# A change to a kernel

A Trainium2 kernel in Tile. Each change is traced through the code before it is run; then its result is given, and at the end why.

## The inputs

From the reference program:

~~~python
kernel_name = 'mk_decoder_preln_d1_seqx_r8_d90bc3'
~~~

The reference program's inputs, by name, type and shape:

~~~text
x: float32 [64, 64, 128]
ctx_1024: float32 [64, 64, 128]
L0_attn_W_DQ: float32 [128, 32]
L0_attn_b_DQ: float32 [32]
L0_attn_W_UQ: float32 [32, 1024]
L0_attn_b_UQ: float32 [1024]
L0_attn_W_DKV: float32 [128, 32]
L0_attn_b_DKV: float32 [32]
L0_attn_W_UK: float32 [32, 1024]
L0_attn_b_UK: float32 [1024]
L0_attn_W_UV: float32 [32, 1024]
L0_attn_b_UV: float32 [1024]
L0_attn_W_QR: float32 [32, 256]
L0_attn_b_QR: float32 [256]
L0_attn_W_KR: float32 [128, 32]
L0_attn_b_KR: float32 [32]
L0_attn_W_O: float32 [1024, 128]
L0_attn_b_O: float32 [128]
L0_xattn_Wg: float32 [128, 8]
L0_xattn_bg: float32 [8]
L0_xattn_W1: float32 [8, 128, 512]
L0_xattn_b1: float32 [8, 512]
L0_xattn_W2: float32 [8, 512, 128]
L0_xattn_b2: float32 [8, 128]
L0_ffn_gate_w: float32 [32, 128]
L0_ffn_gate_bias: float32 [32]
L0_ffn_w_gate: float32 [32, 64, 128]
L0_ffn_w_up: float32 [32, 64, 128]
L0_ffn_w_down: float32 [32, 128, 64]
L0_ffn_sh_gate: float32 [128, 128]
L0_ffn_sh_up: float32 [128, 128]
L0_ffn_sh_down: float32 [128, 128]
~~~

## The kernel

This version passes the check below. Parts that the changes do not touch are left out, as marked.

~~~python
import math
from contextlib import ExitStack
import concourse.bass as bass
import concourse.tile as tile
from concourse import mybir
from concourse.masks import make_identity
from concourse._compat import with_exitstack
F32 = mybir.dt.float32
F32R = mybir.dt.float32r
BF16 = mybir.dt.bfloat16
I32 = mybir.dt.int32
U32 = mybir.dt.uint32
DRAM = bass.MemoryType.DRAM
AF = mybir.ActivationFunctionType
ALU = mybir.AluOpType
AX = mybir.AxisListType
PSUM = bass.MemoryType.PSUM
P = 128
D = 128
B, S = 64, 64
TOK = B * S
TB = 512
NBLK = TOK // TB
NB = TB // S
NT = TB // P
NTT = TOK // P
H = 8
NQ = H // 2
DC = 32
DK = DC + 1
KA = DC + 2 * DK
HG = 3
NG = (H + HG - 1) // HG
EX = 8
TOPK = 2
XT = 512
XC = XT // P
NX = (TOPK * TOK + EX * (XT - 1)) // XT
FC = 4
ER = 32
NCH = ER // 2
GR = 8
EPS = 1e-5
NEVER = -3.0e38
@with_exitstack
def decoder_kernel(ctx: ExitStack, tc: tile.TileContext, a: dict, out: bass.AP):
    nc = tc.nc
    wp = ctx.enter_context(tc.tile_pool(name="weights", bufs=1))
    sm = ctx.enter_context(tc.tile_pool(name="small", bufs=1))
    dram = ctx.enter_context(tc.tile_pool(name="dram", bufs=1, space=DRAM))
    def load(pool, name, shape, src=None, eng=None):
        t = pool.tile(shape, F32, tag=name, name=name)
        (eng or nc.sync).dma_start(out=t, in_=a[name] if src is None else src)
        return t
    def in_tiles(ap, blk):
        return ap[blk * TB : (blk + 1) * TB, :].rearrange("(n p) d -> p n d", p=P)
    xs = wp.tile([P, NTT, D], F32, tag="xs", name="xs")
    def xblk(blk):
        return xs[:, blk * NT : (blk + 1) * NT, :]
    nc.sync.dma_start(out=xblk(0), in_=in_tiles(a["x"], 0))
    ident = wp.tile([P, P], F32, tag="ident", name="ident")
    make_identity(nc, ident)
    neg_half = wp.tile([P, NT], F32, tag="neg_half", name="neg_half")
    nc.gpsimd.memset(neg_half, -0.5)
    def per_row(ap, shape):
        return ap.unsqueeze(ap.ndim).to_broadcast(shape)
    def pair(pool, name, shape):
        return [pool.tile(shape, F32R, tag=name + x, name=name + x) for x in "hl"]
    def split(hi, lo, src, hi_eng=None, lo_eng=None):
        if hi_eng is nc.vector:
            nc.vector.tensor_copy(hi, src)
        else:
            nc.scalar.copy(hi, src)
        (lo_eng or nc.vector).tensor_tensor(lo, src, hi, ALU.subtract)
    def mm3(out, w, x, start, stop):
        nc.tensor.matmul(out, lhsT=w[0], rhs=x[0], start=start, stop=False)
        nc.tensor.matmul(out, lhsT=w[0], rhs=x[1], start=False, stop=False)
        nc.tensor.matmul(out, lhsT=w[1], rhs=x[0], start=False, stop=stop)
    def moments(x):
        nt = x.shape[1]
        stats = sm.tile([P, NT, 6], F32, tag="stats", name="stats", bufs=2)
        mv = sm.tile([P, NT, 2], F32, tag="mv", name="mv", bufs=3)
        for n in range(nt):
            nc.vector.bn_stats(stats[:, n, :], x[:, n, :])
            nc.vector.bn_aggr(mv[:, n, :], stats[:, n, :])
        ve = sm.tile([P, NT], F32, tag="ve", name="ve", bufs=2)
        nc.vector.tensor_scalar(ve[:, 0:nt], mv[:, 0:nt, 1], EPS, None, ALU.add)
        rstd = sm.tile([P, NT], F32, tag="rstd", name="rstd", bufs=3)
        nc.gpsimd.tensor_tensor(rstd[:, 0:nt], ve[:, 0:nt], neg_half[:, 0:nt], ALU.pow)
        return mv, rstd
    def scaled(x, mv, rstd, pool, tag, bufs):
        xn = pool.tile([P, x.shape[1], D], F32, tag=tag, name=tag, bufs=bufs)
        for n in range(x.shape[1]):
            nc.vector.tensor_scalar(xn[:, n, :], x[:, n, :], mv[:, n, 0:1], rstd[:, n : n + 1], ALU.subtract, ALU.mult)
        return xn
    def scaled_act(x, mv, rstd, pool, tag, bufs):
        n = x.shape[1]
        off = sm.tile([P, NT], F32, tag="off", name="off", bufs=2)
        nc.vector.scalar_tensor_tensor(off[:, 0:n], mv[:, 0:n, 0], -1.0, rstd[:, 0:n], ALU.mult, ALU.mult)
        xn = pool.tile([P, n, D], F32, tag=tag, name=tag, bufs=bufs)
        for i in range(n):
            nc.scalar.activation(
                xn[:, i, :], x[:, i, :], AF.Identity, bias=off[:, i : i + 1], scale=rstd[:, i : i + 1]
            )
        return xn
    def transposed(src, ps, tag, cols=NT):
        pt = ps.tile([D, cols * P], F32, tag=tag, name="pt")
        for n in range(cols):
            nc.tensor.transpose(pt[:, n * P : (n + 1) * P], src[:, n, :], ident)
        return pt
    def transposed_back(yT, ps, tag, cols=NT):
        pt = ps.tile([P, cols, D], F32, tag=tag, name="pt")
        for n in range(cols):
            nc.tensor.transpose(pt[:, n, :], yT[:, n * P : (n + 1) * P], ident)
        return pt
    def drain(g):
        for _ in g:
            pass
    def together(main, n_main, side, n_side):
        done = 0
        for i, _ in enumerate(main):
            while side is not None and done < (i + 1) * n_side / n_main:
                if next(side, "end") == "end":
                    side = None
                done += 1
        if side is not None:
            drain(side)
    slots = dram.tile([NX * XT, D], F32, tag="slots", name="slots")
    results = dram.tile([NX * XT, D], F32, tag="results", name="results")
    slot = [wp.tile([P, NTT], U32, tag=f"slot{k}", name=f"slot{k}") for k in range(TOPK)]
    weight = [wp.tile([P, NTT], F32, tag=f"weight{k}", name=f"weight{k}") for k in range(TOPK)]
    expert = wp.tile([P, NX], I32, tag="expert", name="expert")
    tri = wp.tile([P, EX * EX], F32, tag="tri", name="tri")
    ctx_a = ExitStack()
    wa = ctx_a.enter_context(tc.tile_pool(name="attn_w", bufs=1))
    aa = ctx_a.enter_context(tc.tile_pool(name="attn_a", bufs=2))
    ps = ctx_a.enter_context(tc.tile_pool(name="ps_attn", bufs=1, space=PSUM))
    rt = ctx_a.enter_context(tc.tile_pool(name="route", bufs=1))
    ctx_p = ExitStack()
    prep = ctx_p.enter_context(tc.tile_pool(name="prep", bufs=1))
    w_qk = load(prep, "w_qk", [P, H * (KA + DC + 1)])
    w_in = load(wa, "w_in", [P, KA + P + 2])
    w_cq, w_z = w_in[:, 0:KA], w_in[:, KA : KA + P]
    b_cq, b_z = (w_in[:, KA + P + i : KA + P + i + 1] for i in range(2))
    w_uq = w_qk[:, 0 : H * KA].rearrange("p (h c) -> p h c", c=KA)
    w_uk = w_qk[:, H * KA : H * (KA + DC)].rearrange("p (h c) -> p h c", c=DC)
    b_uk = w_qk[:, H * (KA + DC) :]
    m = prep.tile([P, H, KA], F32, tag="m_f", name="m_f")
    for r in (DC, 3 * DC):
        nc.sync.dma_start(out=m[r : r + DC], in_=a["w_qr"])
    nc.sync.dma_start(out=xblk(1), in_=in_tiles(a["x"], 1))
    own = load(prep, "own", [HG * DK, HG])
    w_vo = prep.tile([P, H * (S + D + 1)], F32, tag="w_vo", name="w_vo")
    w_uv = w_vo[:, 0 : H * S].rearrange("p (h c) -> p h c", c=S)
    w_o = w_vo[:, H * S : H * (S + D)].rearrange("p (h c) -> p h c", c=D)
    b_uv = w_vo[:, H * (S + D) :]
    b_o = load(prep, "b_o", [1, D])
    wg = load(rt, "wg", [D, EX])
    bg = load(rt, "bg", [EX, 1])
    m_hl = pair(wa, "m", [P, H, DK])
    ms_hl = pair(prep, "ms", [P, H, KA])
    vo = wa.tile([S + 1, NQ, D], F32, tag="vo", name="vo")
    b_k = wa.tile([HG * DK, NG], F32, tag="b_k", name="b_k")
    bs_k = prep.tile([KA, H], F32, tag="bs_k", name="bs_k")
    CTX = 4
    def context(blk):
        t = rt.tile([D, TB], F32, tag="ctx", name="ctx", bufs=CTX)
        nc.sync.dma_start(out=t, in_=a["ctxT"][:, blk * TB : (blk + 1) * TB])
        return t
    ctxs = {b: context(b) for b in range(CTX)}
    nc.sync.dma_start(out=w_vo, in_=a["w_vo"])
    def groups():
        return [(g, HG * g, min(HG, H - HG * g)) for g in range(NG)]
    UB = 2
    units = [[0], [1]] + [[b, b + 1] for b in range(2, NBLK, UB)]
    kz2 = [wa.tile([KA, H, UB * NB, S], F32R, tag="kz0", name="kz0")]
    cq2 = [wa.tile([KA, UB * NB, 2, S], F32R, tag=f"cq{k}", name=f"cq{k}") for k in range(2)]
    zb2 = [wa.tile([P, UB * NB, 2, DC], F32, tag=f"zb{k}", name=f"zb{k}") for k in range(2)]
    az3 = [wa.tile([S + 1, NQ, P], F32, tag=f"az{k}", name=f"az{k}") for k in range(3)]
    def blank(k, eng):
        eng.memset(cq2[k].bitcast(F32)[:, :, 1, :], 0.0)
        eng.memset(zb2[k], 0.0)
    def place(blk):
        return (0 if blk < 2 else blk // UB % 2), blk % UB * NB
    def seqs(blk):
        return slice(place(blk)[1], place(blk)[1] + NB)
    SL = 5
    agenda = {}
    def plan(at, fn, *args):
        agenda.setdefault(at, []).append((fn, args))
    def prepare_scores():
        for i in range(2):
            hs = slice(i * H // 2, (i + 1) * H // 2)
            pm = ps.tile([DC, H // 2, KA], F32, tag="a", name="pm", bufs=2)
            for h in range(H // 2):
                g = i * H // 2 + h
                nc.tensor.matmul(pm[:, h, :], lhsT=w_uk[:, g, :], rhs=w_uq[:, g, :], start=True, stop=True)
            nc.vector.tensor_copy(m[0:DC, hs], pm)
            nc.scalar.copy(m[2 * DC : 3 * DC, hs], pm)
        pb = ps.tile([KA, H], F32, tag="e", name="pbs")
        for h in range(H):
            nc.tensor.matmul(pb[:, h : h + 1], lhsT=w_uq[:, h, :], rhs=b_uk[:, h : h + 1], start=True, stop=True)
        nc.vector.tensor_copy(bs_k, pb)
    def prepare_packed():
        once = slice(DC, DC + DK)
        for t, ts in zip(m_hl, ms_hl):
            nc.gpsimd.tensor_copy(t, ts[:, :, once])
        pb = ps.tile([HG * DK, NG, HG], F32, tag="e", name="pb")
        for g, h, n in groups():
            nc.tensor.matmul(
                pb[0 : n * DK, g, 0:n], lhsT=w1q[:, h : h + n, :].rearrange("p h c -> p (h c)"),
                rhs=b_uk[:, h : h + n], start=True, stop=True,
            )
        for g, h, n in groups():
            t = prep.tile([HG * DK, HG], F32, tag="b_own", name="b_own", bufs=NG)
            nc.vector.tensor_tensor(t[0 : n * DK, 0:n], pb[0 : n * DK, g, 0:n], own[0 : n * DK, 0:n], ALU.mult)
            nc.vector.tensor_reduce(b_k[0 : n * DK, g : g + 1], t[0 : n * DK, 0:n], AX.X, ALU.add)
    def prepare_values():
        pv = ps.tile([S, NQ, D], F32, tag="a", name="pv", bufs=2)
        for q in range(NQ):
            for j in range(2):
                h = 2 * q + j
                nc.tensor.matmul(pv[:, q, :], lhsT=w_uv[:, h, :], rhs=w_o[:, h, :], start=j == 0, stop=j == 1)
        nc.scalar.copy(vo[0:S], pv)
    def prepare_offset():
        pb = ps.tile([1, D], F32, tag="e", name="pbx")
        for h in range(H):
            nc.tensor.matmul(pb, lhsT=b_uv[:, h : h + 1], rhs=w_o[:, h, :], start=h == 0, stop=h == H - 1)
        nc.vector.tensor_tensor(vo[S : S + 1, 0, :], pb, b_o, ALU.add)
    lns, xTs, zs, held, done = {}, {}, {}, {}, {('k', 0)}
    def ln_moments(blk, part):
        if part == 0:
            lns[blk] = [
                sm.tile(s, F32, tag=n, name=n, bufs=3)
                for n, s in (("l_stats", [P, NT, 6]), ("l_mv", [P, NT, 2]), ("l_rstd", [P, NT]), ("l_off", [P, NT]))
            ]
        stats, mv, rstd, off = lns[blk]
        if part < 2:
            for n in range(2 * part, 2 * part + 2):
                nc.vector.bn_stats(stats[:, n, :], xblk(blk)[:, n, :])
        elif part == 2:
            for n in range(NT):
                nc.vector.bn_aggr(mv[:, n, :], stats[:, n, :])
            nc.vector.tensor_scalar(rstd, mv[:, :, 1], EPS, None, ALU.add)
            nc.gpsimd.tensor_tensor(rstd, rstd, neg_half, ALU.pow)
        else:
            nc.vector.scalar_tensor_tensor(off, mv[:, :, 0], -1.0, rstd, ALU.mult, ALU.mult)
    def ln_scale(blk, part):
        if part == 0:
            held["xn", blk] = aa.tile([P, NT, D], F32, tag="xn", name="xn", bufs=2)
        _, _, rstd, off = lns[blk]
        for n in range(2 * part, 2 * part + 2):
            nc.scalar.activation(
                held["xn", blk][:, n, :], xblk(blk)[:, n, :], AF.Identity, bias=off[:, n : n + 1],
                scale=rstd[:, n : n + 1],
            )
    def x_turned(blk, part):
        if part == 0:
            held["x", blk] = transposed_in(held.pop(("xn", blk)))
        elif part == 1:
            xTs[blk] = aa.tile([D, TB], F32, tag="xT", name="xT", bufs=2)
            nc.scalar.copy(xTs[blk], held.pop(("x", blk)))
    def transposed_in(xn):
        pt = ps.tile([D, TB], F32, tag="a", name="pt", bufs=2)
        for n in range(NT):
            nc.tensor.transpose(pt[:, n * P : (n + 1) * P], xn[:, n, :], ident)
        return pt
    def queries(blk, part):
        cq = cq2[place(blk)[0]][:, seqs(blk), 0, :]
        if part == 0:
            pq = held["q", blk] = ps.tile([KA, NB, S], F32, tag="a", name="pq", bufs=2)
            nc.tensor.matmul(pq.rearrange("p b t -> p (b t)"), lhsT=w_cq, rhs=xTs[blk], start=True, stop=True)
        elif part == 1:
            nc.scalar.activation(cq, held["q", blk], AF.Identity, bias=b_cq[0:KA])
        else:
            pq = held.pop(("q", blk))
            done.add(('q', blk))
            nc.vector.scalar_tensor_tensor(cq[0:DC], pq[0:DC], b_cq[0:DC], cq[0:DC], ALU.add, ALU.subtract)
    def z_unit(blk):
        return blk // UB if blk > 1 else -blk
    def latents(blk, part):
        unit = z_unit(blk)
        if part == 0:
            if unit not in zs:
                zs[unit] = aa.tile([P, UB, TB], F32R, tag="z", name="z", bufs=2)
            pz = held["z", blk] = ps.tile([P, TB], F32, tag="a", name="pz", bufs=2)
            nc.tensor.matmul(pz, lhsT=w_z, rhs=xTs[blk], start=True, stop=True)
        z = zs[unit][:, blk % UB]
        if part == 1:
            nc.scalar.activation(z, held["z", blk], AF.Identity, bias=b_z)
        elif part == 2:
            pz = held.pop(("z", blk))
            nc.vector.scalar_tensor_tensor(z[S:P], pz[S:P], b_z[S:P], z[S:P], ALU.add, ALU.subtract)
    def head_keys(h, part):
        kz = kz2[0][:, h, seqs(0), :]
        if part == 0:
            pk = held["k", h] = ps.tile([KA, NB, S], F32, tag=("b", "c")[h % 2], name="pks", bufs=2 - h % 2)
            o, z = pk.rearrange("p b t -> p (b t)"), zs[0]
            nc.tensor.matmul(o, lhsT=ms_hl[0][:, h, :], rhs=z[:, 0], start=True, stop=False)
            nc.tensor.matmul(o, lhsT=ms_hl[1][0:S, h, :], rhs=z[0:S, 0], start=False, stop=True)
        elif part == 1:
            nc.scalar.activation(kz, held["k", h], AF.Identity, bias=bs_k[:, h : h + 1])
        else:
            pk = held.pop(("k", h))
            r = slice(2 * DC, KA - 1)
            nc.vector.scalar_tensor_tensor(kz[r], pk[r], bs_k[r, h : h + 1], kz[r], ALU.add, ALU.subtract)
    def group_keys(u, g, i, part):
        h0, hn = HG * g, min(HG, H - HG * g)
        unit, rows, b = units[u], hn * DK, b_k[0 : hn * DK, g : g + 1]
        if part == 0:
            if i == 0:
                held["kk", u, g] = [
                    aa.tile([HG * DK, UB, TB], F32R, tag=f"kk{x}", name=f"kk{x}", bufs=2) for x in "hl"
                ]
            pk = held["pk", u, g, i] = ps.tile([HG * DK, TB], F32, tag="a", name="pk", bufs=2)
            w = [t[:, h0 : h0 + hn, :].rearrange("p h c -> p (h c)") for t in m_hl]
            z = zs[z_unit(unit[0])][:, unit[i] % UB]
            nc.tensor.matmul(pk[0:rows], lhsT=w[0], rhs=z, start=True, stop=False)
            nc.tensor.matmul(pk[0:rows], lhsT=w[1][0:S], rhs=z[0:S], start=False, stop=True)
        elif part == 1:
            nc.scalar.activation(
                held["kk", u, g][0][0:rows, i], held["pk", u, g, i][0:rows], AF.Identity, bias=b
            )
        else:
            pk, kk = held.pop(("pk", u, g, i)), held["kk", u, g]
            nc.vector.scalar_tensor_tensor(kk[1][0:rows, i], pk[0:rows], b, kk[0][0:rows, i], ALU.add, ALU.subtract)
            if i == len(unit) - 1:
                n, kz = len(unit), kz2[place(unit[0])[0]]
                all_seqs = slice(seqs(unit[0]).start, seqs(unit[-1]).stop)
                d = [dram.tile([HG * DK, UB * TB], F32, tag=f"kd{x}", name=f"kd{x}", bufs=3) for x in "hl"]
                for x, t in zip(d, kk):
                    nc.sync.dma_start(
                        out=x[0:rows, 0 : n * TB], in_=t[0:rows, 0:n].rearrange("c i t -> c (i t)").bitcast(F32)
                    )
                for r0, width, x in ((0, DC, d[0]), (DC, DK, d[0]), (DC + DK, DK, d[1])):
                    nc.sync.dma_start(
                        out=kz[r0 : r0 + width, h0 : h0 + hn, all_seqs, :].rearrange("c h b t -> c h (b t)").bitcast(F32),
                        in_=x[0:rows, 0 : n * TB].rearrange("(h c) t -> c h t", c=DK)[0:width],
                    )
                held.pop(("kk", u, g))
                if g == NG - 1:
                    done.update(('k', b) for b in unit)
    def block_values(blk, part):
        k, s0 = place(blk)
        if part == 0:
            pv = held["v", blk] = ps.tile([P, NT, DC], F32, tag="e", name="pv")
            z = zs[z_unit(blk)][:, blk % UB]
            for t in range(NT):
                nc.tensor.matmul(pv[:, t, :], lhsT=z[:, t * P : (t + 1) * P], rhs=whole, start=True, stop=True)
        else:
            o = part - 1
            for j in range(2):
                nc.scalar.copy(
                    zb2[k][j * S : (j + 1) * S, s0 + o : s0 + NB : 2, j, :], held["v", blk][o * S : (o + 1) * S]
                )
            if o:
                held.pop(("v", blk))
                done.add(('v', blk))
    scale = 1.0 / math.sqrt(D + DC)
    prs, ats, atTs, pus, pos, pts = {}, {}, {}, {}, {}, {}
    def tile_place(t):
        k, s0 = place(t // NT)
        return k, s0 + t % NT * 2
    def scores(t):
        k, s0 = tile_place(t)
        assert {('q', t // NT), ('k', t // NT)} <= done, (t, done)
        prs[t] = ps.tile([P, H, S], F32, tag="b", name="pr", bufs=2)
        for i in range(2):
            nc.tensor.matmul(
                prs[t], lhsT=cq2[k].rearrange("p b k t -> p (b k t)")[:, (2 * s0 + i) * S : (2 * s0 + i + 2) * S],
                rhs=kz2[k][:, :, s0 + i, :], start=i == 0, stop=i == 1,
            )
    mxs, dens = {}, {}
    def largest(t):
        mxs[t] = sm.tile([P, H], F32, tag="amx", name="amx", bufs=2)
        nc.vector.tensor_reduce(mxs[t], prs[t], AX.X, ALU.max)
    def relative(t):
        shape = [P, H, S]
        ats[t] = aa.tile(shape, F32, tag="at", name="at", bufs=4)
        nc.vector.tensor_tensor(ats[t], prs.pop(t), per_row(mxs.pop(t), shape), ALU.subtract)
    def exponent(t):
        nc.scalar.activation(ats[t], ats[t], AF.Exp, scale=scale)
    def total(t):
        dens[t] = sm.tile([P, H], F32, tag="aden", name="aden", bufs=2)
        nc.vector.tensor_reduce(dens[t], ats[t], AX.X, ALU.add)
    def divided(t):
        nc.vector.reciprocal(dens[t], dens[t])
        nc.gpsimd.tensor_tensor(ats[t], ats[t], per_row(dens.pop(t), [P, H, S]), ALU.mult)
    def turned(t):
        pts[t] = ps.tile([P, NQ, P], F32, tag="c", name="pt_at")
        at = ats.pop(t)
        for q in range(NQ):
            nc.tensor.transpose(pts[t][:, q, :], at[:, 2 * q : 2 * q + 2, :].rearrange("p h t -> p (h t)"), ident)
    def turned_copy(t):
        atTs[t] = aa.tile([P, NQ, P], F32, tag="atT", name="atT")
        nc.scalar.copy(atTs[t], pts.pop(t))
    def values(t):
        k, s0 = tile_place(t)
        assert ('v', t // NT) in done, t
        pu = pus[t] = ps.tile([S, NQ, P], F32, tag="u", name="pu")
        atT = atTs.pop(t)
        for i in range(2):
            r = slice(i * S, (i + 1) * S)
            nc.tensor.matmul(
                pu[:, :, r], lhsT=zb2[k][:, s0 + i].rearrange("p j c -> p (j c)"), rhs=atT[:, :, r],
                start=True, stop=True,
            )
    def values_copy(t):
        nc.scalar.copy(az3[t % 3][0:S], pus.pop(t))
    def added(t):
        az = az3[t % 3]
        pos[t] = ps.tile([P, D], F32, tag="d", name="po")
        for q in range(NQ):
            r = slice(0, S + 1 if q == 0 else S)
            nc.tensor.matmul(pos[t], lhsT=az[r, q, :], rhs=vo[r, q, :], start=q == 0, stop=q == NQ - 1)
    def summed(t):
        nc.vector.tensor_tensor(xs[:, t, :], pos.pop(t), xs[:, t, :], ALU.add)
    two, rows, todo, sent = {}, {}, [], []
    def two_group(t):
        return (t, 1) if t >= NTT - NT else (t // NT * NT, NT)
    def two_stats(t):
        g, n = two_group(t)
        if g == t:
            two[g] = [
                sm.tile(s, F32, tag=k, name=k, bufs=4)
                for k, s in (("t_mv", [P, NT, 2]), ("t_rstd", [P, NT]), ("t_off", [P, NT]))
            ]
            rows[g] = aa.tile([P, n, D], F32, tag=f"xo{n}", name="xo", bufs=4)
        stats = sm.tile([P, 6], F32, tag="t_stats", name="t_stats", bufs=2)
        nc.vector.bn_stats(stats, xs[:, t, :])
        nc.vector.bn_aggr(two[g][0][:, t - g, :], stats)
    def two_scale(g, n, part):
        mv, rstd, off = two[g]
        if part == 0:
            nc.vector.tensor_scalar(rstd[:, 0:n], mv[:, 0:n, 1], EPS, None, ALU.add)
            nc.gpsimd.tensor_tensor(rstd[:, 0:n], rstd[:, 0:n], neg_half[:, 0:n], ALU.pow)
        elif part == 1:
            nc.vector.scalar_tensor_tensor(off[:, 0:n], mv[:, 0:n, 0], -1.0, rstd[:, 0:n], ALU.mult, ALU.mult)
        else:
            i = part - 2
            nc.scalar.activation(
# ... lines 442 to 444 left out
    def send(g, i):
        for k in range(TOPK):
            d = nc.gpsimd.indirect_dma_start(
                out=slots[:, :], out_offset=bass.IndirectOffsetOnAxis(ap=slot[k][:, g + i : g + i + 1], axis=0),
                in_=rows[g][:, i, :], in_offset=None,
            )
            for j in sent:
                tc.declare_no_dep(d.ins, j.ins, reason="every slot is written once")
            sent.append(d)
    shape8 = [P, NTT, EX]
    def rt_tile(name, shape, dtype=F32):
        return rt.tile(shape, dtype, tag=name, name=name)
# ... lines 457 to 459 left out
    def routing_constants():
        nc.gpsimd.memset(ones_b, 1.0)
        nc.gpsimd.memset(tri_b, 1.0)
        nc.gpsimd.affine_select(
            out=tri_b, in_=tri_b, compare_op=ALU.is_gt, fill=0.0, base=0, pattern=[[1, P]], channel_multiplier=-1
        )
        nc.gpsimd.iota(count, [[1, 32]], channel_multiplier=0, allow_small_or_imprecise_dtypes=True)
        nc.gpsimd.memset(zero, 0.0)
    lgT = rt_tile("lgT", [EX, TOK // 2])
    def logits(blk, part):
        if part == 0:
            pl = held["l", blk] = ps.tile([EX, TB], F32, tag="d", name="pl")
            nc.tensor.matmul(pl, lhsT=wg, rhs=ctxs.pop(blk), start=True, stop=True)
            if blk + CTX < NBLK:
                ctxs[blk + CTX] = context(blk + CTX)
        elif part == 1:
            at = blk % 4 * TB
            nc.scalar.activation(lgT[:, at : at + TB], held.pop(("l", blk)), AF.Identity, bias=bg)
    def logits_turned(half):
        pl = ps.tile([P, NTT // 2, EX], F32, tag="e", name="plT")
        for n in range(NTT // 2):
            nc.tensor.transpose(pl[:, n, :], lgT[:, n * P : (n + 1) * P], ident[0:EX, 0:EX])
        nc.vector.tensor_copy(lg[:, half * NTT // 2 : (half + 1) * NTT // 2], pl)
    def best(blk):
        for n in range(blk * NT, (blk + 1) * NT):
            nc.vector.max(top[:, n, :], lg[:, n, :])
        for n in range(blk * NT, (blk + 1) * NT):
            nc.vector.max_index(idx[:, n, :], top[:, n, :], lg[:, n, :])
    def routing():
# ... lines 489 to 502 left out
        pp = ps.tile(shape8, F32, tag="e", name="pp")
        nc.tensor.matmul(
            pp.rearrange("p n e -> p (n e)"), lhsT=tri_b, rhs=mask.rearrange("p n e -> p (n e)"),
            start=True, stop=False,
        )
        for s in range(1, NTT):
# ... lines 509 to 515 left out
        nc.vector.tensor_copy(mine_b, mine)
        pos = rt_tile("pos", shape8)
        nc.vector.tensor_copy(pos, pp)
        yield
        pn = ps.tile([P, EX], F32, tag="e", name="pn")
        nc.tensor.matmul(pn, lhsT=ones_b, rhs=mine_b, start=True, stop=True)
        square = [P, EX, EX]
        full = rt_tile("full", [P, EX])
# ... lines 524 to 528 left out
        tiles = rt_tile("tiles", [P, EX])
# ... lines 530 to 540 left out
        nc.vector.tensor_scalar(base, base, float(XT), None, ALU.mult)
        nc.vector.tensor_tensor(pos, pos, base.unsqueeze(1).to_broadcast(shape8), ALU.add)
        yield
        for k in range(TOPK):
            nc.vector.tensor_tensor(one[k], one[k], pos, ALU.mult)
            nc.vector.tensor_reduce(best2[:, k, :], one[k], AX.X, ALU.add)
            nc.vector.tensor_copy(slot[k], best2[:, k, :])
# ... lines 548 to 556 left out
    def blank_slots(i):
        nc.sync.dma_start(
            out=slots[i * XT : (i + 1) * XT, :].rearrange("(p r) d -> p r d", p=P),
            in_=zero.unsqueeze(1).to_broadcast([P, XC, D]),
        )
    MANUAL = {mybir.EngineType.PE, mybir.EngineType.DVE, mybir.EngineType.Activation}
    manual = tc.manual_schedule(engines=MANUAL)
    manual.__enter__()
    idle = wp.tile([P, TB], BF16, tag="idle", name="idle")
    nc.vector.memset(idle, 0.0)
    warm = ps.tile([P, TB], F32, tag="b", name="warm", bufs=2)
    for i in range(12):
        nc.tensor.matmul(warm, lhsT=idle[:, 0:P], rhs=idle, start=True, stop=True)
    tiny = sm.tile([P, 1], F32, tag="tiny", name="tiny")
    nc.scalar.activation(tiny, neg_half[:, 0:1], AF.Exp)
    blank(0, nc.vector)
    for i in range(3):
        ln_moments(0, i)
    whole = wa.tile([P, DC], F32R, tag="whole", name="whole")
    nc.gpsimd.tensor_tensor(whole, ident[:, 0:DC], ident[:, S : S + DC], ALU.add)
    blank(1, nc.gpsimd)
    for k in range(3):
        nc.gpsimd.memset(az3[k][S : S + 1, 0, :], 1.0)
    routing_constants()
    ln_moments(0, 3)
    for i in range(2):
        ln_scale(0, i)
    prepare_scores()
    for i in range(2):
        x_turned(0, i)
    latents(0, 0)
    latents(0, 1)
    split(*ms_hl, m, hi_eng=nc.vector)
    latents(0, 2)
    jobs = [(queries, 0)] + [(head_keys, h) for h in range(H)]
    jobs[3:3] = [(logits, 0)]
    jobs[5:5] = [(logits, 1)]
    jobs[7:7] = [(x_turned, 1)]
    jobs[9:9] = [(logits, 2)]
    jobs[11:11] = [(latents, 1)]
# ... lines 597 to 603 left out
            ln_moments(1, i)
        if 4 <= i < 6:
            ln_scale(1, i - 4)
    scores(0)
    for i in range(3):
        block_values(0, i)
    w1q = prep.tile([P, H, DK], F32, tag="w1q", name="w1q")
    nc.gpsimd.tensor_copy(w1q, w_uq[:, :, DC : DC + DK])
    prepare_packed()
    prepare_values()
    prepare_offset()
    logits_turned(0)
    nc.sync.dma_start(out=tri, in_=a["tri"].partition_broadcast(P))
    nc.sync.dma_start(out=xs[:, 2 * NT : 4 * NT, :], in_=a["x"][2 * TB : 4 * TB, :].rearrange("(n p) d -> p n d", p=P))
    def job(at, fn, *args):
        plan(at, fn, *args, 0)
        plan(at + 1, fn, *args, 1)
        plan(at + 3, fn, *args, 2)
    def plan_ln(at, blk):
        for i in range(4):
            plan(at + (0, 1, 2, 4)[i], ln_moments, blk, i)
        for i in range(2):
            plan(at + 6 + i, ln_scale, blk, i)
    def plan_values(at, blk):
        for i in range(3):
            plan(at + i, block_values, blk, i)
    def plan_unit(u, at):
        unit = units[u]
        for g in range(NG):
            for i in range(len(unit)):
                job(at, group_keys, u, g, i)
                at += STEP
        for b in unit:
            job(at, queries, b)
            plan_values(at + 1, b)
            at += STEP
        return at
    def plan_start(at, unit):
        for i, b in enumerate(unit):
            plan_ln(at - 9 + 4 * i, b)
        for fn in (x_turned, latents):
            for b in unit:
                job(at, fn, b)
                at += STEP
        return at
    STEP = 2
    at = max(plan_unit(1, 0), 8)
    for i, b in enumerate(units[2]):
        plan_ln(2 * i, b)
    plan(at - 2, lambda: nc.sync.dma_start(out=xs[:, 4 * NT :, :], in_=a["x"][4 * TB :, :].rearrange("(n p) d -> p n d", p=P)))
    for fn in (x_turned, latents):
        for b in units[2]:
            job(at, fn, b)
            at += STEP
    for u in range(2, len(units)):
        at = max(at + 1, units[u - 1][0] * NT * SL + 1 if u > 2 else 0)
        at = plan_unit(u, at)
        if u + 1 < len(units):
            at = max(at + 2, units[u - 1][0] * NT * SL + 20)
            at = plan_start(at, units[u + 1])
    for b in range(4, NBLK):
        job(1 + 2 * (b - 4), logits, b)
    def route():
        logits_turned(1)
        yield
        for b in range(NBLK):
            best(b)
            yield
        yield from routing()
    for i in range(NX):
        plan(2 + i // 2, blank_slots, i)
    routes = route()
    routed = False
    def each(fn, t):
        if 0 <= t < NTT:
            fn(t)
    def now(at):
        nonlocal routed
        for fn, args in agenda.pop(at, ()):
            fn(*args)
        if not routed and at >= ROUTE and not any(k[0] == "v" for k in held):
            routed = next(routes, "end") == "end"
    ROUTE = 11
    SENDS = 2
    t = 0
    while t < NTT + 5 or agenda:
        assert not agenda or min(agenda) >= SL * t, min(agenda)
        if t == 3:
            ctx_p.close()
            stg = ctx_a.enter_context(tc.tile_pool(name="staged", bufs=1))
            kz2.append(stg.tile([KA, H, UB * NB, S], F32R, tag="kz1", name="kz1"))
# ... lines 695 to 711 left out
        if 0 <= t - 5 < NTT:
            g, n = two_group(t - 5)
            if t - 5 == g + n - 1:
                for i, at in enumerate((4, 7, *range(8, 8 + n))):
                    plan(SL * t + at, two_scale, g, n, i)
        now(SL * t + 4)
        if routed:
# ... lines 719 to 726 left out
    wf = ctx.enter_context(tc.tile_pool(name="ffn_w", bufs=1))
    f_gate, f_up = (pair(wf, n, [D, NCH + 1, P]) for n in ("f_gate", "f_up"))
    f_down = pair(wf, "f_down", [P, NCH + 1, D])
    gate_w = pair(wf, "gate_w", [D, ER])
    gate_b = load(wf, "gate_b", [P, ER], a["gate_b"].partition_broadcast(P))
    ctx_x = ExitStack()
    xa = ctx_x.enter_context(tc.tile_pool(name="expert_a", bufs=2))
    ps = ctx_x.enter_context(tc.tile_pool(name="ps_expert", bufs=2, space=PSUM))
    def ffn_weights():
        def one(pr, at, src):
            st = xa.tile([P, 512], F32, tag="st", name="st")
            if src.ndim == 2:
                v = st[:, 0 : src.shape[-1]]
            else:
                v = st[:, 0 : src.shape[-1] * src.shape[-2]].rearrange("p (c d) -> p c d", d=src.shape[-1])
            nc.sync.dma_start(out=v, in_=src)
            split(at(pr[0]), at(pr[1]), v)
        one(gate_w, lambda t: t, a["gate_w"])
        yield
        for k in [NCH, *range(0, NCH, 4)]:
            s = slice(k, k + (1 if k == NCH else 4))
            for pr, n in ((f_gate, "f_gate"), (f_up, "f_up"), (f_down, "f_down")):
                one(pr, lambda t: t[:, s, :], a[n][:, s, :])
                yield
    def fetch(i):
        e = nc.sync.value_load(expert[0:1, i : i + 1], min_val=0, max_val=EX - 1)
        st = xa.tile([P, 2, FC * P], F32, tag="ws", name="ws")
        nc.sync.dma_start(out=st[:, 0, :], in_=a["w1"][bass.ds(e, 1)].rearrange("o p f -> (o p) f"))
        nc.sync.dma_start(
            out=st[:, 1, :].rearrange("p (c d) -> p c d", d=D),
            in_=a["w2"][bass.ds(e, 1)].rearrange("o (c p) d -> p (o c) d", p=P),
        )
        w = xa.tile([P, 2, 2, FC * P], F32R, tag="w", name="w", bufs=3)
        split(w[:, 0], w[:, 1], st, hi_eng=nc.vector, lo_eng=nc.gpsimd)
        b = xa.tile([P, FC + 1], F32, tag="b", name="b", bufs=3)
        nc.sync.dma_start(out=b, in_=a["b12"][bass.ds(e, 1)].rearrange("o p k -> (o p) k"))
        x = xa.tile([P, XC, D], F32, tag="x", name="x", bufs=3)
        nc.sync.dma_start(out=x, in_=slots[i * XT : (i + 1) * XT, :].rearrange("(p c) d -> p c d", c=XC))
        return w, b, x
    def expert_tiles():
        fetched = {i: fetch(i) for i in range(2)}
        xTs = {}
        def turn(i):
            pt = transposed(fetched[i][2], ps, "t", XC)
            xTs[i] = [xa.tile([D, XT], F32R, tag=f"xT{k}", name=f"xT{k}") for k in "hl"]
            split(*xTs[i], pt)
        turn(0)
        hs, pys = {}, {}
        def finish(i):
            yT = xa.tile([D, XT], F32, tag="yT", name="yT")
            nc.scalar.activation(yT, pys.pop(i), AF.Identity, bias=fetched[i][1][:, FC : FC + 1])
            return yT
        def store(i, yT):
            pt = transposed_back(yT, ps, "t", XC)
            y = xa.tile([P, XC, D], F32, tag="y", name="y")
            nc.scalar.copy(y, pt)
            nc.sync.dma_start(out=results[i * XT : (i + 1) * XT, :].rearrange("(p c) d -> p c d", c=XC), in_=y)
        def up(i, f):
            w, b, _ = fetched[i]
            ph = ps.tile([P, XT], F32, tag="ph", name="ph", bufs=3)
            s = slice(f * P, (f + 1) * P)
            mm3(ph, (w[:, 0, 0, s], w[:, 1, 0, s]), xTs[i], True, True)
            h = xa.tile([P, XT], F32, tag="h", name="h", bufs=3)
            nc.scalar.activation(h, ph, AF.Relu, bias=b[:, f : f + 1])
            hs[i, f] = [xa.tile([P, XT], F32R, tag=f"h{k}", name=f"h{k}", bufs=4) for k in "hl"]
            split(*hs[i, f], h, hi_eng=nc.vector if f % 2 else None)
        def down(i, f):
            if f == 0:
                pys[i] = ps.tile([D, XT], F32, tag="py", name="py")
            w = fetched[i][0]
            s = slice(f * P, (f + 1) * P)
            mm3(pys[i], (w[:, 0, 1, s], w[:, 1, 1, s]), hs.pop((i, f)), f == 0, f == FC - 1)
        steps = [(i, f) for i in range(NX) for f in range(FC)]
# ... lines 800 to 821 left out
    fa = ctx.enter_context(tc.tile_pool(name="ffn_a", bufs=2))
    ps = ctx.enter_context(tc.tile_pool(name="ps_ffn", bufs=1, space=PSUM))
    gathered = {}
    def gather(blk, n, k):
        if n == 0 and k == 0:
            gathered[blk] = [fa.tile([P, NT, D], F32, tag=f"g{k}", name=f"g{k}") for k in range(TOPK)]
        t = blk * NT + n
        nc.gpsimd.indirect_dma_start(
            out=gathered[blk][k][:, n, :], out_offset=None, in_=results[:, :],
            in_offset=bass.IndirectOffsetOnAxis(ap=slot[k][:, t : t + 1], axis=0),
        )
    CH = NCH + 1
    def chunk(q):
        blk, k = divmod(q, CH)
        return blk, (k if blk == NBLK - 1 else (k - 1) % CH)
    xTs, pts, cds, cs, pgu, gus, hs, accs = {}, {}, {}, {}, {}, {}, {}, {}
    def routed_weights(xT):
        shape = [P, NT, ER]
        def tiny(name, shape):
            return sm.tile(shape, F32, tag=name, name=name)
        pl = ps.tile(shape, F32, tag="t", name="pl")
# ... lines 843 to 904 left out
        pt = ps.tile([ER, TB], F32, tag="t", name="pt")
# ... lines 906 to 908 left out
        cT = fa.tile([ER, TB], F32, tag="c32T", name="c32T")
        nc.scalar.copy(cT, pt)
        d = dram.tile([ER, TB], F32, tag="c32d", name="c32d", bufs=2)
        nc.sync.dma_start(out=d, in_=cT)
        yield d
    def warm_up(n):
        t = ps.tile([P, TB], F32, tag="ps", name="warm", bufs=6)
        for _ in range(n):
            nc.tensor.matmul(t, lhsT=idle[:, 0:P], rhs=idle, start=True, stop=True)
    WARM = (5, 5, 5, 2)
    def normal(blk, n):
# ... lines 920 to 926 left out
        stats = sm.tile([P, 6], F32, tag="fstats", name="fstats", bufs=2)
        nc.vector.bn_stats(stats, x)
        yield
        mv = sm.tile([P, 2], F32, tag="fmv", name="fmv", bufs=3)
        nc.vector.bn_aggr(mv, stats)
        yield
        rstd = sm.tile([P, 1], F32, tag="frstd", name="frstd", bufs=3)
# ... lines 934 to 937 left out
        off = sm.tile([P, 1], F32, tag="foff", name="foff", bufs=2)
# ... lines 939 to 941 left out
        xn = fa.tile([P, D], F32, tag="xn", name="xn")
# ... lines 943 to 945 left out
        if n == 0:
            xTs[blk] = [fa.tile([D, TB], F32R, tag=f"xT{k}", name=f"xT{k}", bufs=3) for k in "hl"]
            pts[blk] = ps.tile([D, TB], F32, tag="t", name="pt")
# ... lines 949 to 960 left out
    APART = 3
    Y = (2, 2, 2, 2, 2)
    PARTS = 5 + sum(Y) + (NT - 1) * APART
    def start(blk):
        tiles = []
        for i in range(PARTS):
            if i % APART == 0 and i // APART < NT:
                tiles.append(normal(blk, i // APART))
            for g in list(tiles):
                if next(g, "end") == "end":
                    tiles.remove(g)
            yield
        for cds[blk] in routed_weights(xTs[blk]):
            yield
    def up(q):
        blk, k = chunk(q)
        pgu[q] = [ps.tile([P, TB], F32, tag="ps", name=n, bufs=6) for n in ("pg", "pu")]
        for p, w in zip(pgu[q], (f_gate, f_up)):
            mm3(p, (w[0][:, k, :], w[1][:, k, :]), xTs[blk], True, True)
    def gate(q):
        gus[q] = fa.tile([P, TB], F32, tag="g", name="g", bufs=GB)
        nc.scalar.activation(gus[q], pgu[q][0], AF.Silu)
    def gated(q):
        nc.vector.tensor_tensor(gus[q], gus[q], pgu.pop(q)[1], ALU.mult)
    def combine(blk, i):
        cs[blk, i] = fa.tile([P, 2, TB], F32, tag="c", name="c", bufs=3)
        rows = cds[blk].rearrange("(k j) t -> j k t", j=2)
        for j in range(2):
            nc.sync.dma_start(
                out=cs[blk, i][j * 64 : (j + 1) * 64], in_=rows[j, 2 * i : 2 * i + 2, :].partition_broadcast(64)
            )
    def weighted(q):
        blk, k = chunk(q)
        if k < NCH:
            nc.gpsimd.tensor_tensor(gus[q], gus[q], cs[blk, k // 2][:, k % 2, :], ALU.mult)
    def high(q):
        hs[q] = [fa.tile([P, TB], F32R, tag=f"h{i}", name=f"h{i}", bufs=8) for i in "hl"]
        nc.scalar.copy(hs[q][0], gus[q])
    def low(q):
        nc.vector.tensor_tensor(hs[q][1], gus.pop(q), hs[q][0], ALU.subtract)
    def down(q):
        blk, k = chunk(q)
        if q % CH == 0:
            accs[blk] = ps.tile([D, TB], F32, tag="acc", name="acc")
        mm3(accs[blk], (f_down[0][:, k, :], f_down[1][:, k, :]), hs.pop(q), q % CH == 0, q % CH == CH - 1)
    def end(blk):
        yT = fa.tile([D, TB], F32, tag="yT", name="yT", bufs=1)
        acc = accs.pop(blk)
        x, to = xblk(blk), in_tiles(out, blk)
        halves = 2 if blk == NBLK - 1 else 1
        width = NT // halves
        for i in range(halves):
            r = slice(i * width * P, (i + 1) * width * P)
            nc.scalar.copy(yT[:, r], acc[:, r])
        for _ in range(ENDS):
            yield
        pt = ps.tile([P, NT, D], F32, tag="t", name="pt")
        for i in range(halves):
            r = slice(i * width, (i + 1) * width)
            for n in range(i * width, (i + 1) * width):
                nc.tensor.transpose(pt[:, n, :], yT[:, n * P : (n + 1) * P], ident)
            nc.vector.tensor_tensor(x[:, r], pt[:, r], x[:, r], ALU.add)
            nc.sync.dma_start(out=to[:, r], in_=x[:, r])
        yield
    FAST = 9
    HOLD, RATE, START1, GB, OFF, ENDS = 7, 0.6, 4, 13, 4, 3
    def weigh_at(q):
        if 0 < q < CH:
            return max(q + 1, HOLD + int((q - 1) * RATE))
        return q + 1
# ... lines 1031 to 1046 left out
    NQC = NBLK * CH
    at = {}
    for q in range(NQC):
# ... lines 1050 to 1052 left out
        if chunk(q)[1] % 2 == 0 and chunk(q)[1] < NCH:
            c = w - 5 if q >= CH else max(w - 5, HOLD - 1)
            if q >= 7:
                c = max(c, weigh_at(q - 5))
            at.setdefault(c, {}).setdefault(combine, []).append(q)
    starts, ends = [first], []
    def parts():
        for g in list(starts):
            for _ in range(2 if s < FAST else 1):
                if g in starts and next(g, "end") == "end":
                    starts.remove(g)
    for s in range(NQC + 8):
        now = at.get(s, {})
        for b in range(1, NBLK):
            if s == (START1 if b == 1 else (b - 1) * CH - OFF):
                starts.append(start(b))
        for q in now.get(high, ()):
# ... lines 1070 to 1098 left out
def laid_out(i):
    import numpy as np
    g = {k: np.asarray(v) for k, v in i.items()}
    f = np.float32
    def c(v):
        return np.ascontiguousarray(v)
    at, xa, ff = "L0_attn_", "L0_xattn_", "L0_ffn_"
    stack = [*range(DC), *range(DK), *range(DK)]
    def heads(w, b, width):
        return np.concatenate([w, b[None]], 0).reshape(DK, H, width).transpose(2, 1, 0)[:, :, stack]
    def flat(v):
        return v.reshape(P, -1)
    def column(v):
        return np.concatenate([v, np.zeros(P - len(v), f)])[:, None]
    def per_head(w):
        return w.reshape(DC, H, D).transpose(2, 1, 0)
    w_uv = np.zeros((D, NQ, 2, 2, DC), f)
    for j in range(2):
        w_uv[:, :, j, j, :] = per_head(g[at + "W_UV"])[:, j::2, :]
    z_w = np.concatenate([g[at + "W_DKV"], g[at + "W_KR"]], 1)
    z_b = np.concatenate([g[at + "b_DKV"], g[at + "b_KR"]])
    b_dq, one = g[at + "b_DQ"], np.ones(1, f)
    def columns(routed, shared):
        m = np.concatenate([routed.reshape(ER * 64, D), shared], 0)
        return c(m.reshape(NCH + 1, P, D).transpose(2, 0, 1))
    down = np.concatenate(
        [g[ff + "w_down"].transpose(0, 2, 1).reshape(ER * 64, D), g[ff + "sh_down"].T], 0
    )
    return {
        "x": g["x"].reshape(TOK, D),
        "ctxT": c(g["ctx_1024"].reshape(TOK, D).T),
        "w_in": c(np.concatenate([
            g[at + "W_DQ"], g[at + "W_DQ"], np.zeros((D, 1), f), g[at + "W_DQ"], np.zeros((D, 1), f), z_w, z_w,
            column(np.concatenate([b_dq, b_dq, one, b_dq, one])), column(np.concatenate([z_b, z_b])),
        ], 1)),
        "w_qk": c(np.concatenate([
            flat(heads(g[at + "W_UQ"], g[at + "b_UQ"], D)), flat(per_head(g[at + "W_UK"])), g[at + "b_UK"].reshape(H, D).T
        ], 1)),
        "w_qr": c(heads(g[at + "W_QR"], g[at + "b_QR"], DC)),
        "own": c(np.repeat(np.eye(HG, dtype=f), DK, 0)),
        "w_vo": c(np.concatenate([
            flat(w_uv), flat(g[at + "W_O"].reshape(H, D, D).transpose(1, 0, 2)), g[at + "b_UV"].reshape(H, D).T
        ], 1)),
        "b_o": g[at + "b_O"][None],
        "wg": g[xa + "Wg"],
        "bg": g[xa + "bg"][:, None],
        "tri": c(np.tril(np.ones((8, 8), f), -1).reshape(-1)),
        "b12": c(np.concatenate([g[xa + "b1"].reshape(EX, FC, P), g[xa + "b2"][:, None]], 1).transpose(0, 2, 1)),
        "w1": g[xa + "W1"],
        "w2": g[xa + "W2"],
# ... lines 1149 to 1151 left out
        "f_up": columns(g[ff + "w_up"], g[ff + "sh_up"]),
        "f_down": c(down.reshape(NCH + 1, P, D).transpose(1, 0, 2)),
    }
def kernel(**inputs):
# ... lines 1156 to 1159 left out
    for name, v in laid_out(inputs).items():
        arrays[f"in_{name}"] = v
        aps[name] = nc.dram_tensor(f"in_{name}", v.shape, mybir.dt.from_np(v.dtype), kind="ExternalInput").ap()
    out = nc.dram_tensor("out_x", (TOK, D), F32, kind="ExternalOutput").ap()
    with tile.TileContext(nc, schedule_with_timeline_sim=True) as tc:
        decoder_kernel(tc, aps, out)
    r = run_bass_kernel_spmd(nc, [arrays], core_ids=[0])
    return r.results[0]["out_x"].reshape(B, S, D)
~~~

## The check

Each version is built for the chip and then run in the instruction-level simulator with its race detector on. The run must end, and the outputs must be finite and agree with the reference within bounds. A version can fail by a data race, a semaphore race, a deadlock, NaN or inf, wrong values, a read of memory that it has not written, or a refusal by the build. The simulator fills memory that was never written with NaN and refuses most reads of bytes that still belong to an earlier tile. Tile gives a tile its slot at its first write; tiles of one tag take their slots in the order in which the code first writes them, while other ready work may be reordered; a deadlock over slots is found when the kernel is built.

## Change 1, to the kernel above

~~~diff
--- before.py
+++ after.py
@@ -151,10 +151,10 @@
     nc.sync.dma_start(out=xblk(1), in_=in_tiles(a["x"], 1))
     own = load(prep, "own", [HG * DK, HG])
     w_vo = prep.tile([P, H * (S + D + 1)], F32, tag="w_vo", name="w_vo")
-    w_uv = w_vo[:, 0 : H * S].rearrange("p (h c) -> p h c", c=S)
-    w_o = w_vo[:, H * S : H * (S + D)].rearrange("p (h c) -> p h c", c=D)
-    b_uv = w_vo[:, H * (S + D) :]
-    b_o = load(prep, "b_o", [1, D])
+    w_uv = w_vo[:, 0 : H * (S + 1)].rearrange("p (h c) -> p h c", c=S + 1)
+    w_o = w_vo[:, H * (S + 1) :].rearrange("p (h c) -> p h c", c=D)
+    b_o = prep.tile([S + 1, D], F32, tag="b_o", name="b_o")
+    nc.sync.dma_start(out=b_o[S : S + 1], in_=a["b_o"])
     wg = load(rt, "wg", [D, EX])
     bg = load(rt, "bg", [EX, 1])
     m_hl = pair(wa, "m", [P, H, DK])
@@ -204,7 +204,9 @@
     def prepare_packed():
         once = slice(DC, DC + DK)
         for t, ts in zip(m_hl, ms_hl):
-            nc.gpsimd.tensor_copy(t, ts[:, :, once])
+            nc.vector.tensor_copy(t, ts[:, :, once])
+        w1q = prep.tile([P, H, DK], F32, tag="w1q", name="w1q")
+        nc.vector.tensor_copy(w1q, w_uq[:, :, once])
         pb = ps.tile([HG * DK, NG, HG], F32, tag="e", name="pb")
         for g, h, n in groups():
             nc.tensor.matmul(
@@ -215,18 +217,15 @@
             t = prep.tile([HG * DK, HG], F32, tag="b_own", name="b_own", bufs=NG)
             nc.vector.tensor_tensor(t[0 : n * DK, 0:n], pb[0 : n * DK, g, 0:n], own[0 : n * DK, 0:n], ALU.mult)
             nc.vector.tensor_reduce(b_k[0 : n * DK, g : g + 1], t[0 : n * DK, 0:n], AX.X, ALU.add)
-    def prepare_values():
-        pv = ps.tile([S, NQ, D], F32, tag="a", name="pv", bufs=2)
-        for q in range(NQ):
-            for j in range(2):
-                h = 2 * q + j
-                nc.tensor.matmul(pv[:, q, :], lhsT=w_uv[:, h, :], rhs=w_o[:, h, :], start=j == 0, stop=j == 1)
-        nc.scalar.copy(vo[0:S], pv)
-    def prepare_offset():
-        pb = ps.tile([1, D], F32, tag="e", name="pbx")
-        for h in range(H):
-            nc.tensor.matmul(pb, lhsT=b_uv[:, h : h + 1], rhs=w_o[:, h, :], start=h == 0, stop=h == H - 1)
-        nc.vector.tensor_tensor(vo[S : S + 1, 0, :], pb, b_o, ALU.add)
+    def prepare_values(q):
+        pv = ps.tile([S + 1, D], F32, tag="e", name="pvo")
+        for j in range(2):
+            h = 2 * q + j
+            nc.tensor.matmul(pv, lhsT=w_uv[:, h, :], rhs=w_o[:, h, :], start=j == 0, stop=j == 1)
+        nc.scalar.copy(vo[:, q, :], pv)
+        if q == 0:
+            r = slice(S, S + 1)
+            nc.vector.tensor_tensor(vo[r, 0, :], vo[r, 0, :], b_o[r], ALU.add)
     lns, xTs, zs, held, done = {}, {}, {}, {}, {('k', 0)}
     def ln_moments(blk, part):
         if part == 0:
@@ -411,8 +410,7 @@
         az = az3[t % 3]
         pos[t] = ps.tile([P, D], F32, tag="d", name="po")
         for q in range(NQ):
-            r = slice(0, S + 1 if q == 0 else S)
-            nc.tensor.matmul(pos[t], lhsT=az[r, q, :], rhs=vo[r, q, :], start=q == 0, stop=q == NQ - 1)
+            nc.tensor.matmul(pos[t], lhsT=az[:, q, :], rhs=vo[:, q, :], start=q == 0, stop=q == NQ - 1)
     def summed(t):
         nc.vector.tensor_tensor(xs[:, t, :], pos.pop(t), xs[:, t, :], ALU.add)
     two, rows, todo, sent = {}, {}, [], []
@@ -564,9 +562,11 @@
     manual.__enter__()
     idle = wp.tile([P, TB], BF16, tag="idle", name="idle")
     nc.vector.memset(idle, 0.0)
-    warm = ps.tile([P, TB], F32, tag="b", name="warm", bufs=2)
-    for i in range(12):
-        nc.tensor.matmul(warm, lhsT=idle[:, 0:P], rhs=idle, start=True, stop=True)
+    def warm_up(n):
+        warm = ps.tile([P, TB], F32, tag="u", name="warm")
+        for i in range(n):
+            nc.tensor.matmul(warm, lhsT=idle[:, 0:P], rhs=idle, start=True, stop=True)
+    warm_up(12)
     tiny = sm.tile([P, 1], F32, tag="tiny", name="tiny")
     nc.scalar.activation(tiny, neg_half[:, 0:1], AF.Exp)
     blank(0, nc.vector)
@@ -576,14 +576,16 @@
     nc.gpsimd.tensor_tensor(whole, ident[:, 0:DC], ident[:, S : S + DC], ALU.add)
     blank(1, nc.gpsimd)
     for k in range(3):
-        nc.gpsimd.memset(az3[k][S : S + 1, 0, :], 1.0)
+        nc.gpsimd.memset(az3[k][S : S + 1], 1.0)
     routing_constants()
     ln_moments(0, 3)
     for i in range(2):
         ln_scale(0, i)
     prepare_scores()
-    for i in range(2):
-        x_turned(0, i)
+    warm_up(8)
+    x_turned(0, 0)
+    warm_up(3)
+    x_turned(0, 1)
     latents(0, 0)
     latents(0, 1)
     split(*ms_hl, m, hi_eng=nc.vector)
@@ -607,11 +609,7 @@
     scores(0)
     for i in range(3):
         block_values(0, i)
-    w1q = prep.tile([P, H, DK], F32, tag="w1q", name="w1q")
-    nc.gpsimd.tensor_copy(w1q, w_uq[:, :, DC : DC + DK])
     prepare_packed()
-    prepare_values()
-    prepare_offset()
     logits_turned(0)
     nc.sync.dma_start(out=tri, in_=a["tri"].partition_broadcast(P))
     nc.sync.dma_start(out=xs[:, 2 * NT : 4 * NT, :], in_=a["x"][2 * TB : 4 * TB, :].rearrange("(n p) d -> p n d", p=P))
@@ -661,6 +659,8 @@
         if u + 1 < len(units):
             at = max(at + 2, units[u - 1][0] * NT * SL + 20)
             at = plan_start(at, units[u + 1])
+    for q in range(NQ):
+        plan((1, 3, 5, 11)[q], prepare_values, q)
     for b in range(4, NBLK):
         job(1 + 2 * (b - 4), logits, b)
     def route():
@@ -683,7 +683,7 @@
             fn(*args)
         if not routed and at >= ROUTE and not any(k[0] == "v" for k in held):
             routed = next(routes, "end") == "end"
-    ROUTE = 11
+    ROUTE = 12
     SENDS = 2
     t = 0
     while t < NTT + 5 or agenda:
@@ -1112,9 +1112,10 @@
         return np.concatenate([v, np.zeros(P - len(v), f)])[:, None]
     def per_head(w):
         return w.reshape(DC, H, D).transpose(2, 1, 0)
-    w_uv = np.zeros((D, NQ, 2, 2, DC), f)
+    w_uv = np.zeros((D, NQ, 2, S + 1), f)
     for j in range(2):
-        w_uv[:, :, j, j, :] = per_head(g[at + "W_UV"])[:, j::2, :]
+        w_uv[:, :, j, j * DC : (j + 1) * DC] = per_head(g[at + "W_UV"])[:, j::2, :]
+        w_uv[:, :, j, S] = g[at + "b_UV"].reshape(H, D).T[:, j::2]
     z_w = np.concatenate([g[at + "W_DKV"], g[at + "W_KR"]], 1)
     z_b = np.concatenate([g[at + "b_DKV"], g[at + "b_KR"]])
     b_dq, one = g[at + "b_DQ"], np.ones(1, f)
@@ -1137,7 +1138,7 @@
         "w_qr": c(heads(g[at + "W_QR"], g[at + "b_QR"], DC)),
         "own": c(np.repeat(np.eye(HG, dtype=f), DK, 0)),
         "w_vo": c(np.concatenate([
-            flat(w_uv), flat(g[at + "W_O"].reshape(H, D, D).transpose(1, 0, 2)), g[at + "b_UV"].reshape(H, D).T
+            flat(w_uv), flat(g[at + "W_O"].reshape(H, D, D).transpose(1, 0, 2))
         ], 1)),
         "b_o": g[at + "b_O"][None],
         "wg": g[xa + "Wg"],
~~~

### Trace

1. The hunks in order.
 - `w_vo` views: `w_uv` takes 8*65 columns, `w_o` the rest; `b_uv` goes; `b_o` becomes `[65, D]` with only row 64 loaded.
 - `prepare_packed`: the `m_hl` copies and `w1q` move onto VectorE.
 - `prepare_values(q)`: `[65, 128]` in PSUM tag "e"; the tag "a" form and `prepare_offset` go.
 - `added`: all 65 rows for each `q`.
 - warm-up: a function on tag "u", called with 12, 8 and 3.
 - `az3` memset: row 64 for all four `q`.
 - removals after `block_values(0, i)`; plans at 1, 3, 5, 11; `ROUTE` 12.
 - `laid_out`: `w_uv` gains column S; the `b_UV` tail goes.

2. Do the host and device layouts agree? The tile has 8*(64+128+1) = 1544 columns. The new views take 0:520 and 520:1544, which is 1024 = 8*128. On the host `(D, 4, 2, 65)` flattens to 128 x 520, and with 1024 of `w_o` makes 1544. Head h = 2q+j sits at index 2q+j in both. For j=1, columns 32:64 receive `per_head(...)[:, 1::2, :]`, shape (128, 4, 32). Column 64 receives `[:, j::2]`, shape (128, 4). The shapes match the assignments, and the rest is zero from `np.zeros`.

3. Is the arithmetic the same? For q=0, `pv` = sum over j of `w_uv[:, h, :].T @ w_o[:, h, :]`; rows 0:32 carry head 0, rows 32:64 head 1, and row 64 carries the bias products of heads 0 and 1. The old row 64 of q=0 carried all eight heads. Now `added` multiplies row 64 of each of four `q` by 1.0 and accumulates from `start=q == 0` to `q == NQ - 1`, so all eight bias products are summed. `b_o` enters once, at q=0. Equal apart from rounding.

4. Who writes each newly read byte? `az[64, q, :]` for q=1..3 was unread before; `nc.gpsimd.memset(az3[k][S : S + 1], 1.0)` now covers [1, 4, 128] for each of the three k. `values_copy` writes only `[0:S]`, so the ones survive reuse. `vo[64, q, :]` comes from `nc.scalar.copy(vo[:, q, :], pv)` over 65 partitions. `b_o[64]` comes from its DMA; rows 0:64 of `b_o` are never read.

5. Are the new operands legal? `pv` is 128 fp32 per partition, 512 bytes, one bank. It is written by TensorE and read by ScalarE. The add on `vo[r, 0, :]` has two SBUF inputs and its output, all starting at partition 64. The Trainium skill's Vector page warns of two SBUF inputs starting in different quadrants; both here start in the same one. The add follows the ScalarE copy through a data dependency on `vo`.

6. Can tag "e", one slot, be requested while another tile holds it? Under the manual order on PE and ScalarE, a `prepare_values` matmul placed between part 0 and part 2 of `block_values` would wait for a copy queued later, a deadlock. By hand: `plan_unit(1, 0)` puts group keys at 0, 2, 4, reaches at=6 for queries, and `plan_values(7, 1)` gives 7, 8, 9. Values of block 2 start from `plan_unit(2, 17)`: six jobs, at=29, values at 30, 31, 32; block 3 at 32, 33, 34. The new plans at 1, 3, 5, 11 miss every window. Each allocates, fills and copies in one call, so nothing stays open between calls. Before the loop, `block_values(0)`, `pb` and `plT` each finish before the next.

7. Does routing meet it? At 11 `ROUTE` is 12, so `logits_turned(1)`, the first "e" request of `route`, comes at 12. Eight `best` steps take 13 to 20 and `routing` starts at 21, one later than before. `lgT` for block 7 is filled at 7+1 = 8, which precedes 12. Could `pp` straddle step 30, when block 2 values open? Some yields of `routing` are in left-out lines and cannot be counted. The printed `tensor_copy(pos, pp)` precedes its yield, and nine steps lie between 21 and 30. No printed line makes them meet.

8. Are sources still alive? `prepare_values(3)` at 11 falls in t=2 (5*2+1). `ctx_p.close()` runs at t == 3, step 15, so `w_vo` is read before the pool closes. `ps` is still the attention pool.

9. Is `vo[:, 3]` written before `added(0)`? The calls of `added` are in left-out lines. Printed facts: `two_group(t - 5)` handles a tile five trips on, after its sum, and `at` has four buffers, so a stage around trip 3 or later fits. Trip 2 before substep 1 would need the whole softmax, turn and value chain within two trips. Not proved, but the printed depth speaks against it.

10. Does the warm-up on "u" stall? Three `warm` tiles reuse one slot, each accessed only by TensorE matmuls in program order; no later instruction is needed to free them. `values` is the next user, long after, and opens with `start=True`. Banks: a2, b2, c, d, e, u = 8, unchanged. The 8-matmul and 3-matmul runs are on either side of `x_turned(0, 0)`, which uses tag "a". The later `def warm_up(n)` rebinds the name only after these calls, and its own calls come after it.

11. `w1q` is now local to `prepare_packed` and both its write and its three group reads are there. Its old definition came after the left-out head-key loop, so no earlier reader loses it. `m_hl` is F32R copied from F32R on VectorE, whose queue already holds the `split` writes of `ms_hl`; the group-key matmuls depend on it through the tile. The removed gpsimd copies drop only their own waits. `prep` sizes are unchanged: `b_o` still takes 512 bytes per partition.

12. Weighing: layout, bias sum, row 64 initialisation and the "e" windows all close. The riskiest new access is `vo[:, 3]`, written as late as step 11 and read by `added(0)`; `two_group(t - 5)` makes trip 2 too early for that read. Next is `routing` shifted by one step around tag "e", closed by the distance to step 30. The forecast is that the kernel builds, ends and agrees.

Verdict before the run: it passes the check (chance of passing: 87 in 100).

### Result

The version passed the check.

## Why change 1 passed

A near version deadlocked:

~~~text
DeadlockException: Deadlock detected!
Tile pvo_541 (needed by I-542, InstMatmult from kernel.py::224) is waiting for a slot of tag 'e' of pool 'ps_attn' (bufs=1); all of that tag's slots are held by pv_518.
If the tiles on a line above must be live at the same time, raise bufs= for their tag or give some of them another tag.
  line 1165, in kernel: with tile.TileContext(nc, schedule_with_timeline_sim=True) as tc:
~~~

From that version to this one:

~~~diff
--- before.py
+++ after.py
@@ -661,5 +661,5 @@
             at = plan_start(at, units[u + 1])
     for q in range(NQ):
-        plan(4 + 2 * q, prepare_values, q)
+        plan((1, 3, 5, 11)[q], prepare_values, q)
     for b in range(4, NBLK):
         job(1 + 2 * (b - 4), logits, b)
@@ -684,5 +684,5 @@
         if not routed and at >= ROUTE and not any(k[0] == "v" for k in held):
             routed = next(routes, "end") == "end"
-    ROUTE = 11
+    ROUTE = 12
     SENDS = 2
     t = 0
~~~

The easiest place to break is tag "e" of `ps_attn`, which has one slot. `block_values(1, ...)` is planned by `plan_values(7, 1)`: its `pv` is filled at 7 and copied out at 8 and 9. The line `plan((1, 3, 5, 11)[q], prepare_values, q)` puts every `pvo` outside 7 to 9, and block 2 opens `pv` only at 30. Each `prepare_values(q)` call fills and reads `pvo` before it returns.

The near version used `4 + 2 * q`, that is 4, 6, 8 and 10. At 8 the agenda runs part 1 of `block_values(1, ...)`, then `prepare_values(2)`, whose matmul needs the slot. `pv` is released only after the part 2 copy at 9. In ScalarE's manual order that copy stands behind the copy of `pvo` into `vo`, which waits for the matmul. The message names this pair of tiles: `pvo_541` waits and `pv_518` holds. That `pv_518` belongs to block 1 is likely, drawn from the agenda.

The deciding rule, from the code and the message, is that a one-slot tile must not be requested between its holder's first write and last read when a fixed engine order puts that last read behind work that waits for the new tile. `ROUTE` 12 moves `logits_turned(1)` off step 11; 12 is also outside the window. Its separate effect is not run.

On a chip. No chip run of this version is shown, and a pass in the simulator leaves that open.

The trace in hindsight. The forecast was right. Step 6 decided it: it named the cycle and counted the `block_values` windows as 7, 8, 9 and 30 to 34, which recount correctly against plans at 1, 3, 5 and 11. Step 7 rested on left-out yields of `routing`, and step 9 on left-out calls of `added`. Step 12 then leans on step 9, saying `two_group(t - 5)` "makes trip 2 too early", which the printed lines do not prove. It also ranks `vo[:, 3]` above tag "e", where the near version broke. The pass settles both doubts for the simulator: no deadlock between `pp` and the values of block 2, and no read of `vo` before its write.

To carry over. When work using a one-slot PSUM tag is moved into a planned schedule with fixed engine order, list the steps over which every other tile of that tag stays open and check that no new request falls between its first write and its last read.
